# A change to a kernel

A Trainium2 kernel in raw Bass. Each change is traced through the code before it is run; then its result is given, and at the end why.

## The inputs

From the reference program:

~~~python
kernel_name = 'mk_hybrid_d1_jaxref_r8_b95f43'
~~~

The reference program's inputs, by name, type and shape:

~~~text
L0_attn_a_x: float32 [16, 256, 128]
L0_attn_a_Wq: float32 [128, 128]
L0_attn_a_Wk: float32 [128, 128]
L0_attn_a_Wv: float32 [128, 128]
L0_attn_a_Wbeta: float32 [64, 128]
L0_attn_a_bbeta: float32 [64]
L0_attn_a_Wmix: float32 [64, 128]
L0_attn_a_bmix: float32 [64]
L0_attn_a_Wout: float32 [128, 128]
L0_attn_a_bout: float32 [128]
L0_attn_a_ln_g: float32 [128]
L0_attn_a_ln_b: float32 [128]
L0_attn_b_Wq: float32 [128, 128]
L0_attn_b_bq: float32 [128]
L0_attn_b_Wk: float32 [128, 8]
L0_attn_b_bk: float32 [8]
L0_attn_b_Wv: float32 [128, 8]
L0_attn_b_bv: float32 [8]
L0_attn_b_Wo: float32 [128, 128]
L0_attn_b_bo: float32 [128]
L0_ffn_Wg: float32 [8, 128, 512]
L0_ffn_Wu: float32 [8, 128, 512]
L0_ffn_Wd: float32 [8, 512, 128]
~~~

## The kernel

This version passes the check below. Parts that the changes do not touch are left out, as marked.

~~~python
from collections import namedtuple
from contextlib import ExitStack
import numpy as np
import concourse.bass as bass
from concourse import mybir
F32 = mybir.dt.float32
F32R = mybir.dt.float32r
BF16 = mybir.dt.bfloat16
ALU = mybir.AluOpType
ACT = mybir.ActivationFunctionType
AX = mybir.AxisListType
P = 128
NSEQ, SEQ, C = 16, 256, 128
TOK = 512
SUB = TOK // P
NT = NSEQ * SEQ // TOK
SPT = TOK // SEQ
HA, DA, MA = 32, 4, 2
HB, DB = 16, 8
NE, FFN = 8, 512
FC = FFN // P
# ... lines 22 to 24 left out
NG, NJ = 4, 4
# ... lines 26 to 29 left out
HFRING = 3
WRING = 3
def constants():
# ... lines 33 to 56 left out
    for j in range(NJ):
        hi = np.zeros((P, P), np.float32)
        lo = np.zeros((P, P), np.float32)
        for g in range(NG):
            for x in range(DB):
                src = (NJ * g + j) * DB + x
# ... lines 63 to 86 left out
UNIT = NE * FC
TANH = (NT - 1) * UNIT
# ... lines 89 to 92 left out
LAG = 3
# ... lines 94 to 99 left out
BQK_TILE = 4
BQK_SLOT = a_slot(BQK_TILE) + 2
G_FIRST = a_slot(0) - 15
G_LAST = ffn_slot(2 * NT - 1) + UNIT + LAG + 2
# ... lines 104 to 128 stand in the diff
    if key[0] == "back":
        return back_cell(key[1])[2]
# ... lines 131 to 143 stand in the diff
        for name, (r, point, _) in A_CELL.items():
            put(a_slot(t) + r, point, ("a", t, name))
        for name, (r, point, _) in B_CELL.items():
            put(b_slot(t) + r, point, ("b", t, name))
# ... lines 148 to 161 left out
def after(eng, sem, n):
    if n > 0:
        eng.wait_ge(sem, n)
def program(nc, a_x, a_Wq, a_Wk, a_Wv, a_Wbeta, a_bbeta, a_Wmix, a_bmix, a_Wout, a_bout, a_ln_g, a_ln_b,
            b_Wq, b_bq, b_Wk, b_bk, b_Wv, b_bv, b_Wo, b_bo, f_Wg, f_Wu, f_Wd, consts, out):
    ctx = ExitStack()
    with ctx:
        def sb(name, shape, dt=F32):
            return ctx.enter_context(nc.sbuf_tensor(name, shape, dt))
        def sem(name):
            return ctx.enter_context(nc.semaphore(name))
        def sems(prefix, names):
            return namedtuple(prefix, names)(*[sem(f"{prefix}_{n}") for n in names.split()])
        def spread(ap, n):
# ... lines 176 to 191 stand in the diff
            at, w = CPOS[name]
            return CST[:, at:at + w]
        ident = cst("ident")
# ... lines 195 to 206 left out
        MASKB = sb("MASKB", [P, 3, P], BF16)
# ... lines 208 to 220 left out
        W = sb("W", [P, WRING, 2, 3, FFN], F32R)
        XTH = sb("XTH", [P, 2, TOK], F32R)
        XTL = sb("XTL", [P, 2, TOK], F32R)
        SG = sb("SG", [P, 2, TOK])
        HF = sb("HF", [P, HFRING, TOK])
# ... lines 226 to 231 left out
        at = {"now": arena}
# ... lines 233 to 243 left out
        WRAW = here("WRAW", s_at, 6, P)
        WT = here("WT", s_at + 4 * 768, 6, P)
# ... lines 246 to 279 left out
        KST = take("KST", TOK, dt=F32R)
        Q2 = take("Q2", 2, NJ, SEQ, dt=F32R)
        PT = take("PT", 3 * NG, TOK)
# ... lines 283 to 288 left out
        NM = take("NM", 2, 2, HB)
# ... lines 290 to 293 left out
        pr = sems("prep", "wt wtc la ones wb mask wout ba bmix bqkr bqk zero wh wl wld")
# ... lines 295 to 298 left out
        A = sems("a", "proj roped gated valued u_k u_q ex re phi_k phi_q clip scaled beta scan prod0 prod1 num den dp rc wgt rep "
                      "rs ay y xb z zsum zg zb done")
        B = sems("b", "proj roped u_q u_k hi lo v_ready v_used st_ready st_used kst_ready kst_used row_ready row_used nmh nml "
                      "q2_ready q2_used t_ready t_used pv os turn ro o ot otc out biased done")
        F = sems("f", "gate up sil half mul hh hl hlv down ys back done")
# ... lines 304 to 327 left out
        def b_tiles(g):
            return tiles(g, b_slot, -21, 35)
# ... lines 330 to 343 left out
        def consumed(key):
# ... lines 345 to 351 left out
            if kind == "a":
                if name in PROJ:
                    return proj_read(t, name)
                return {"den": (A.dp, t + 1), "rep0": (A.rs, 2 * t + 1), "rep1": (A.rs, 2 * t + 2),
# ... lines 356 to 358 left out
            if name in ("qst0", "qst1", "qst2", "qst3"):
                return B.st_used, NJ * t + int(name[3]) + 1
            if name == "kst":
                return B.kst_used, t + 1
# ... lines 363 to 370 stand in the diff
                    "ot": lambda: (B.otc, n + 1),
                    "out": lambda: (B.done, n + 1)}[name[0]]()
        def raw_load(sp, x):
# ... lines 374 to 384 left out
        def _(sp):
# ... lines 386 to 388 left out
            sp.dma_start(X[:, 0, :, :], x_tok[:, 0]).then_inc(ld.x0, 16)
# ... lines 390 to 396 left out
            sp.dma_start(X[:, 1, :, :], x_tok[:, 1]).then_inc(ld.x1, 16)
            raw_load(sp, 1)
            for n in range(2, NT):
                sp.dma_start(X[:, n, :, :], x_tok[:, n]).then_inc(ld.x, 16)
# ... lines 401 to 417 left out
            for x in range(NE, 2 * NT * NE):
# ... lines 419 to 424 left out
                if x % NE == 4 and x // NE > NT:
                    t = x // NE - NT - 1
                    sp.wait_ge(F.done, NT + t + 1)
                    sp.dma_start(o_tok[:, t], X[:, t, :, :]).then_inc(stored, 16)
            sp.wait_ge(F.done, 2 * NT)
            sp.dma_start(o_tok[:, NT - 1], X[:, NT - 1, :, :]).then_inc(stored, 16)
            sp.wait_ge(stored, 16 * NT)
        @block.gpsimd
        def _(g):
            def norm_rs(s, t, m):
                g.wait_ge(s.mv, SUB * (m + 1))
                after(g, s.rs, m)
                g.tensor_scalar(t.VE[:, :], t.MV[:, :, 1], LN_EPS, None, ALU.add).then_inc(s.ve, 1)
# ... lines 438 to 441 left out
                g.tensor_tensor(t.NM[:, :], t.MV[:, :, 0], t.RSTD[:, :], ALU.mult).then_inc(s.nm, 1)
# ... lines 443 to 518 left out
            def early(slot):
# ... lines 520 to 526 left out
                half = DB // 2
# ... lines 528 to 530 left out
                if slot == first + 1:
                    g.tensor_copy(hd(1)[:, :, 0:half], wq[:, :, half:DB]).then_inc(pr.wb, 1)
                    g.tensor_copy(hd(1)[:, :, half:DB], wq[:, :, 0:half]).then_inc(pr.wb, 1)
                if slot == first + 2:
                    g.tensor_copy(hd(2), spread(WKB[:, :], HB)).then_inc(pr.wb, 1)
                if slot == first + 3:
                    g.tensor_copy(hd(3)[:, :, 0:half], spread(WKB[:, half:DB], HB)).then_inc(pr.wb, 1)
                    g.tensor_copy(hd(3)[:, :, half:DB], spread(WKB[:, 0:half], HB)).then_inc(pr.wb, 1)
# ... lines 539 to 547 left out
                if slot == first + 6:
                    g.wait_ge(ld.masks, 16)
                    for k in range(2):
                        g.tensor_copy(MASKB[:, k, :], MRAW[:, k, :]).then_inc(pr.mask, 1)
                    g.tensor_copy(MASKB[:, 2, :], ident).then_inc(pr.mask, 1)
# ... lines 553 to 556 left out
                if slot == first + 8:
# ... lines 558 to 560 left out
                    g.tensor_copy(br(1)[:, :, 0:half], bq[:, :, half:DB]).then_inc(pr.bqkr, 1)
                    g.tensor_copy(br(1)[:, :, half:DB], bq[:, :, 0:half]).then_inc(pr.bqkr, 1)
                    g.tensor_copy(br(2), spread(BRAW[:, C:], HB)).then_inc(pr.bqkr, 1)
                    g.tensor_copy(br(3)[:, :, 0:half], spread(BRAW[:, C + half:], HB)).then_inc(pr.bqkr, 1)
                    g.tensor_copy(br(3)[:, :, half:DB], spread(BRAW[:, C:C + half], HB)).then_inc(pr.bqkr, 1)
# ... lines 566 to 584 left out
        def _(act):
            def norm_apply(s, t, m, dst, src):
                act.wait_ge(s.nb, m + 1)
                for k in range(SUB):
                    act.activation(dst[:, k, :], src(k), ACT.Identity, bias=t.NB[:, k:k + 1],
                                   scale=t.RSTD[:, k:k + 1]).then_inc(s.xn, 1)
            def gate_act(n):
# ... lines 592 to 600 stand in the diff
                act.activation(HH[:, n % HRING, :], HF[:, n % HFRING, :], ACT.Copy).then_inc(F.hh, 1)
            def evacuate(s):
                act.wait_ge(F.down, UNIT * (s + 1))
                after(act, F.back, s)
                act.activation(YS[:, :], dbank, ACT.Copy, scale=1.0 if s < NT - 1 else 0.5).then_inc(F.ys, 1)
            def ffn_hi(s, bank):
                act.wait_ge(n_f.tp, s + 1)
                after(act, F.up, UNIT * (s - 1))
                act.activation(XTH[:, s % 2, :], bank, ACT.Copy).then_inc(n_f.hi, 1)
            def in_hi(m, bank):
# ... lines 611 to 616 left out
                act.activation(XH[:, :], bank, ACT.Copy).then_inc(n_in.hi, 1)
            def weights_hi(x):
# ... lines 619 to 622 left out
                act.activation(W[:, x % WRING, 0, :, :], WS[:, x % 2, :, :], ACT.Copy).then_inc(pr.wh, 1)
            def side_a(t, r):
# ... lines 625 to 630 left out
                if r in (-7, -5):
# ... lines 632 to 634 left out
                    act.activation(TB[:, m, :], sbank[bank_of(("a", t, f"b{m}"))], ACT.Tanh, bias=BA[:, 0, m:m + 1],
                                   scale=0.5).then_inc(A.gated, 1)
                if r == -4:
                    act.wait_ge(*proj_done(t, "mx"))
                    after(act, A.wgt, t)
                    act.activation(MIX[:, :], sbank[bank_of(("a", t, "mx"))][:, 0:SEQ], ACT.Tanh, bias=BMIXD[:, 1:2],
                                   scale=0.5).then_inc(A.gated, 1)
                if r == -3:
# ... lines 643 to 646 left out
                    act.activation(EX[:, :, :], U[:, :, :], ACT.Exp).then_inc(A.ex, 1)
# ... lines 648 to 650 left out
                if r in (7, 8):
# ... lines 652 to 654 left out
                    act.activation(RS[:, m, :], sbank[bank_of(("a", t, f"rep{m}"))], ACT.Copy).then_inc(A.rs, 1)
# ... lines 656 to 658 left out
                if r == 30:
                    after(act, n_f.tp, t)
                    norm_apply(n_f, TF, t, XNF, lambda k: X[:, t, k, :])
# ... lines 662 to 673 stand in the diff
                    if t < 2:
                        act.wait_ge(A.zsum, NT - 1 + t)
                    norm_apply(n_in, TIN, NT + t, XN[:, t % 2, :, :], lambda k: X[:, t, k, :])
                if r == -18:
                    in_hi(NT + t, sbank[bank_of(("b", t, "turn"))])
                if r in (-5, -4):
# ... lines 680 to 682 left out
                    act.activation(QKH[:, i, :], QK[:, i, :], ACT.Copy).then_inc(B.hi, 1)
                for j, at in enumerate((-3, -2, -2, -1)):
                    if r == at:
                        act.wait_ge(B.st_ready, NJ * t + j + 1)
                        after(act, B.q2_ready, 4 * t)
# ... lines 688 to 709 stand in the diff
                        act.wait_ge(B.ot, n + 1)
                        after(act, B.out, n)
                        act.activation(OT[:, :], sbank[bank_of(("b", t, ("ot", b)))][:, 0:2 * C], ACT.Copy).then_inc(B.otc, 1)
                if r == 32:
                    after(act, n_f.tp, NT + t)
                    norm_apply(n_f, TF, NT + t, XNF, lambda k: X[:, t, k, :])
                if r == 34:
                    ffn_hi(NT + t, sbank[bank_of(("b", t, "fturn"))])
# ... lines 718 to 724 stand in the diff
            act.wait_ge(pr.bmix, 2)
            for slot in range(G_FIRST, G_LAST + 1):
                for s in range(2 * NT):
                    if slot == ffn_slot(s) + UNIT + LAG:
                        evacuate(s)
# ... lines 730 to 735 stand in the diff
                for t, r in a_tiles(slot):
                    side_a(t, r)
                for t, r in b_tiles(slot):
# ... lines 739 to 743 left out
                if slot == a_slot(NT - 1) + 11:
                    act.wait_ge(pr.zero, 2)
                    act.activation(VF[:, :, DB], ONES[:, 0:SUB], ACT.Copy).then_inc(pr.zero, 1)
                if slot == BQK_SLOT + 1:
                    act.wait_ge(pr.bqk, 1)
                    act.activation(BQK[:, :], abank[:, 0:4], ACT.Copy).then_inc(pr.bqk, 1)
        @block.tensor
        def _(pe):
            SQ, SL, SK, SKL, SKONE, SID = 0, 1, 2 * NJ, 2 * NJ + 1, 2 * NJ + 2, 2 * NJ + 3
            def split_product(dst, wh, wl, xh, xl, start=True, stop=True):
                pe.matmul(dst, wh, xh, start=start, stop=False)
                pe.matmul(dst, wh, xl, start=False, stop=False)
                return pe.matmul(dst, wl, xh, start=False, stop=stop)
            def gate(n):
                s, x, cols = n // UNIT, n // FC, slice(n % FC * P, (n % FC + 1) * P)
                if n % UNIT == 0:
# ... lines 760 to 780 stand in the diff
                low_done(pe, n)
                if n % UNIT == 0:
                    after(pe, F.ys, s)
                w = x % WRING
                split_product(dbank, W[:, w, 0, 2, cols], W[:, w, 1, 2, cols], HH[:, n % HRING, :],
                              HL[:, n % HRING, :], start=(n % UNIT == 0),
                              stop=(n % UNIT == UNIT - 1)).then_inc(F.down, 1)
            def turn(s, m, dst, src):
# ... lines 789 to 797 left out
            def project(t, name, dst):
                pe.wait_ge(n_in.lo, t + 1)
                if name == "mx":
                    for b in range(SPT):
                        cols = slice(b * SEQ, (b + 1) * SEQ)
# ... lines 803 to 817 left out
            def denominators(t, dst):
# ... lines 819 to 825 left out
                x.then_inc(A.den, 1)
# ... lines 827 to 832 left out
            def project_z(t, dst):
                pe.wait_ge(A.y, t + 1)
                for k in range(SUB):
                    cols = slice(k * P, (k + 1) * P)
                    x = pe.matmul(dst[:, cols], Y[:, cols], WOUT[:, :], start=True, stop=True)
                x.then_inc(A.z, 1)
            def a_cell(t, name, dst):
# ... lines 840 to 847 left out
                elif name == "z":
                    project_z(t, dst)
                elif name == "fturn":
                    turn(n_f, t, dst, XNF)
            def rows(t, b, i):
                if (b, i) == (0, 0):
                    pe.wait_ge(B.kst_used, t + 1)
# ... lines 855 to 899 stand in the diff
                for g in range(NG):
                    x = pe.matmul(r3(dst[g * RG:(g + 1) * RG, :], 2)[:, :, P:SEQ], VF[:, 2 * b + 1, :],
                                  r3(PT[:, g, z * SEQ:(z + 1) * SEQ], 2), start=False, stop=True,
                                  skip_group_check=True)
                x.then_inc(B.pv, 1)
            def turn_sums(n, a, dst):
                pe.wait_ge(B.os, 2 * (n + 1))
                for j in range(NJ):
                    at = (j % 2) * SEQ + a * P
                    m = pe.transpose(dst[:, j * P:(j + 1) * P], OS[:, j // 2, at:at + P], ident)
                m.then_inc(B.turn, 1)
            def turn_out(n, dst):
# ... lines 912 to 915 left out
                m.then_inc(B.ot, 1)
# ... lines 917 to 932 left out
            def project_b(t, i, dst):
                pe.wait_ge(n_in.lo, NT + t + 1)
                split_product(dst, WBH[:, i, :], WBL[:, i, :], XH[:, :], XL[:, :]).then_inc(B.proj, 1)
# ... lines 936 to 979 left out
            def side(slot, point):
# ... lines 981 to 983 left out
                for key in CELLS.get((slot, point), []):
# ... lines 985 to 989 left out
                    elif key[0] == "a":
                        a_cell(key[1], key[2], dst)
                    else:
                        b_cell(key[1], key[2], dst)
            pe.wait_ge(ld.tables, 16)
            pe.wait_ge(ld.wa, 96)
            for k in range(6):
                w = P if k in (0, 1, 2, 5) else HA * MA
                src = WRAW[0:w, k, :]
# ... lines 999 to 1005 stand in the diff
            pe.wait_ge(pr.la, 19)
            pe.wait_ge(pr.wout, 2)
            pe.wait_ge(pr.ones, 2)
            pe.wait_ge(pr.ba, 2)
            for slot in range(G_FIRST, G_LAST + 1):
                n = unit_of(slot)
                if n is not None:
# ... lines 1013 to 1021 left out
                if slot == BQK_SLOT:
                    pe.wait_ge(pr.bqkr, 6)
                    pe.wait_ge(A.ay, 2 * BQK_TILE)
                    for k in range(4):
                        m = pe.matmul(abank[:, k:k + 1], BQKR[:, k, :], ONES[0:1, 0:1], start=True, stop=True)
                    m.then_inc(pr.bqk, 1)
                if slot == b_slot(0) - 15:
                    pe.wait_ge(ld.sel, 16)
                    pe.wait_ge(ld.bb, 48)
                    pe.wait_ge(pr.mask, 3 + SUB)
                    pe.wait_ge(pr.wb, 10)
                    pe.wait_ge(pr.zero, 3)
# ... lines 1034 to 1040 stand in the diff
                after(v, s.mv, SUB * m)
                for i in range(SUB):
                    v.bn_stats(t.ST[:, i, :], src(i)).then_inc(s.st, 1)
                v.wait_ge(s.st, SUB * (m + 1))
                after(v, s.nm, m)
                for i in range(SUB):
                    v.bn_aggr(t.MV[:, i, :], t.ST[:, i, :]).then_inc(s.mv, 1)
            def norm_lo(s, m, src, hi, lo):
                v.wait_ge(s.hi, m + 1)
                v.tensor_tensor(lo, src, hi.bitcast(F32), ALU.subtract).then_inc(s.lo, 1)
# ... lines 1051 to 1057 stand in the diff
                v.tensor_tensor(HL[:, n % HRING, :], HF[:, n % HFRING, :], HH[:, n % HRING, :].bitcast(F32),
                                ALU.subtract).then_inc(F.hlv, 1)
            def hidden(n):
                low_done(v, n - HFRING)
                gated = SG[:, n % 2, :]
                if n >= TANH:
                    v.wait_ge(F.half, n - TANH + 1)
# ... lines 1065 to 1071 stand in the diff
                v.tensor_tensor(x, x, by_sub(bank), ALU.add).then_inc(F.done, 1)
            def rope_part(t, k, name, table, dst):
                v.wait_ge(*proj_done(t, name))
                after(v, (A.u_k, A.u_q)[k], t)
                after(v, A.y, t)
                v.tensor_tensor(seqs(dst), seqs(sbank[bank_of(("a", t, name))]), spread(cst(table), SPT),
                                ALU.mult).then_inc(A.roped, 1)
            def phi(t, k):
# ... lines 1080 to 1083 left out
                v.scalar_tensor_tensor(KV[:, 4, :] if k == 0 else PQ[:, :], EX[:, k, :], 1.0, U[:, k, :],
                                       ALU.min, ALU.add).then_inc((A.phi_k, A.phi_q)[k], 1)
            def keyed(t, c):
# ... lines 1087 to 1089 left out
                v.tensor_tensor(KV[:, c, :], KV[:, 4, :], sbank[bank_of(("a", t, f"v{c}"))],
                                ALU.mult).then_inc(A.valued, 1)
            def scan(t, m, c):
# ... lines 1093 to 1096 left out
                v.tensor_tensor_scan(S[:, m, c, :], BETA[:, m, :], KV[:, c, :], 0.0, ALU.mult,
                                     ALU.add).then_inc(A.scan, 1)
            def product(t, c):
                v.wait_ge(A.scan, 10 * t + SCANS.index((0, c)) + 1)
                v.wait_ge(A.phi_q, t + 1)
                v.tensor_tensor(S[:, 0, c, :], S[:, 0, c, :], PQ[:, :], ALU.mult).then_inc(A.prod0, 1)
            def weighted(t, m):
# ... lines 1104 to 1106 left out
                v.tensor_tensor(AY[:, m, :], RS[:, m, :], abank, ALU.mult).then_inc(A.ay, 1)
            def side_a(t, r):
# ... lines 1109 to 1137 left out
                if r == 4:
                    v.wait_ge(A.den, t + 1)
                    v.tensor_scalar(DP[:, :], sbank[bank_of(("a", t, "den"))][:, 0:SEQ], DEN_EPS, None,
                                    ALU.add).then_inc(A.dp, 1)
                    v.wait_ge(A.dp, t + 1)
                    v.reciprocal(RC[:, :], DP[:, :]).then_inc(A.rc, 1)
                if r == 5:
                    v.wait_ge(A.rc, t + 1)
                    v.wait_ge(*proj_read(t, "mx"))
                    after(v, A.rep, 2 * t)
                    v.scalar_tensor_tensor(WGT[:, :], MIX[:, :], 1.0, RC[:, :], ALU.add,
                                           ALU.mult).then_inc(A.wgt, 1)
# ... lines 1150 to 1153 left out
                if r == 21:
# ... lines 1155 to 1157 left out
                    v.tensor_tensor(Z[:, :, :], XN[:, t % 2, :, :], by_sub(sbank[bank_of(("a", t, "z"))]),
                                    ALU.add).then_inc(A.zsum, 1)
                if r == 22:
                    v.wait_ge(A.zsum, t + 1)
                    norm_stats(n_z, TZ, t, lambda i: Z[:, i, :])
                if r == 28:
                    v.wait_ge(A.done, t + 1)
# ... lines 1165 to 1180 stand in the diff
                after(v, B.q2_ready, 2 * (n - 1))
                dst = lambda a, r: NMP[:, b, a, :, :].rearrange("p j (g r) -> p g j r", g=NG)[:, :, :, r]
                src = lambda a: NM[:, b, a, :].rearrange("p (g j) -> p g j", g=NG)
                for a in range(2):
                    v.tensor_copy(dst(a, 3 * DB), src(a)).then_inc(B.nmh, 1)
                v.wait_ge(B.nmh, 2 * (n + 1))
                for a in range(2):
                    v.tensor_tensor(dst(a, 3 * DB + 1), src(a), dst(a, 3 * DB).bitcast(F32),
                                    ALU.subtract).then_inc(B.nml, 1)
            def gather_sums(n, a, bank):
                v.wait_ge(B.turn, 2 * n + a + 1)
# ... lines 1192 to 1197 left out
                v.tensor_tensor(OB[:, a, :, :, :], acc[:, :, :, 0:DB], ro, ALU.mult).then_inc(B.o, 1)
            def residual_b(t, b):
                v.wait_ge(B.out, SPT * t + b + 1)
                v.wait_ge(B.biased, t + 1)
                xs = X[:, t, 2 * b:2 * b + 2, :]
                bank = sbank[bank_of(("b", t, ("out", b)))]
                v.tensor_tensor(xs, xs, bank[:, 0:2 * C].rearrange("p (a c) -> p a c", a=2),
                                ALU.add).then_inc(B.done, 1)
            def rope_b(t, k, name, table, dst, bias):
                v.wait_ge(*bproj_done(t, name))
                after(v, (B.u_q, B.u_k)[k], t)
                v.scalar_tensor_tensor(seqs(dst), seqs(sbank[bank_of(("b", t, name))]), bias, spread(cst(table), SPT),
                                       ALU.add, ALU.mult).then_inc(B.roped, 1)
# ... lines 1211 to 1214 left out
            def copy_v(t):
                src = sbank[bank_of(("b", t, "v"))][:, 0:SUB * DB].rearrange("p (s c) -> p s c", s=SUB)
                v.wait_ge(B.v_ready, t + 1)
                after(v, B.pv, 4 * t)
                v.tensor_tensor(VF[:, :, 0:DB], src, spread(BV[:, :], SUB), ALU.add).then_inc(B.v_used, 1)
            def side_b(t, r):
# ... lines 1221 to 1231 left out
                if r == -6:
                    rope_b(t, 1, "k", "cos_b", B1[:, 1, :], BQK[:, 2:3])
                    rope_b(t, 1, "ks", "sin_b", B2[:, 1, :], BQK[:, 3:4])
                if r == -4:
                    copy_v(t)
                    split_b(t, 0)
                if r == -3:
# ... lines 1239 to 1245 stand in the diff
                            gather_sums(n, a, sbank[bank_of(("b", t, ("sums", b, a)))])
                    if r == B_CELL["out", b][0]:
                        residual_b(t, b)
                if r == 30:
                    v.wait_ge(B.done, SPT * (t + 1))
                    norm_stats(n_f, TF, NT + t, lambda i: X[:, t, i, :])
                if r == 34:
                    norm_lo(n_f, NT + t, sbank[bank_of(("b", t, "fturn"))], XTH[:, t % 2, :], XTL[:, t % 2, :])
# ... lines 1254 to 1256 left out
            v.wait_ge(pr.wtc, 6)
# ... lines 1258 to 1265 left out
            for c in range(DA):
                v.tensor_copy(dh(4 + c), spread(hd(2)[:, c, :], DA)).then_inc(pr.la, 1)
            for m in range(MA):
                hm = WT[:, 3, 0:HA * MA].rearrange("p (h m) -> p m h", m=MA)
                v.tensor_copy(dh(8 + m), spread(hm[:, m, :], DA)).then_inc(pr.la, 1)
# ... lines 1271 to 1279 left out
            v.tensor_scalar(WOUT[:, :], WT[:, 5, :], 0.5, None, ALU.mult).then_inc(pr.wout, 1)
            v.wait_ge(pr.ba, 2)
            v.tensor_tensor(BMIXD[:, 0:1], BA[:, 1, 0:1], BA[:, 1, 1:2], ALU.subtract).then_inc(pr.bmix, 1)
            v.wait_ge(pr.bmix, 1)
            v.tensor_scalar(BMIXD[:, 1:2], BMIXD[:, 0:1], cst("sign"), None, ALU.mult).then_inc(pr.bmix, 1)
# ... lines 1285 to 1302 stand in the diff
                    side_b(t, r)
                for s in range(2 * NT):
                    if slot == ffn_slot(s) + back_cell(s)[0]:
                        residual(s, sbank[bank_of(("back", s))])
# ... lines 1307 to 1340 left out
~~~

## The check

Each version is built for the chip and then run in the instruction-level simulator with its race detector on. The run must end, and the outputs must be finite and agree with the reference within bounds. A version can fail by a data race, a semaphore race, a deadlock, NaN or inf, wrong values, a read of memory that it has not written, or a refusal by the build. The simulator fills memory that was never written with NaN and refuses most reads of bytes that still belong to an earlier tile.

## Change 1, to the kernel above

~~~diff
--- before.py
+++ after.py
@@ -104,25 +104,27 @@
 def unit_of(g):
     s = g // UNIT if g < UNIT * NT else (g - GAP) // UNIT if g >= UNIT * NT + GAP else -1
     return UNIT * s + (g - ffn_slot(s)) if 0 <= s < 2 * NT else None
-A_CELL = {"turn": (-12, 2, 2), "k": (-9, 1, 1), "ks": (-8, 1, 2), "b0": (-8, 2, 3), "q": (-7, 1, 1), "qs": (-6, 1, 2),
-          "b1": (-6, 2, 3), "mx": (-5, 1, 1), "v0": (1, 1, 1), "den": (3, 2, 2), "v1": (4, 1, 1), "v2": (6, 0, 1),
-          "rep0": (6, 1, 2), "rep1": (7, 1, 3), "v3": (8, 1, 1), "z": (20, 2, 3), "fturn": (31, 1, 3)}
+A_CELL = {"turn": (-12, 2, 1), "k": (-9, 1, 0), "ks": (-8, 1, 1), "b0": (-8, 2, 2), "q": (-7, 1, 0), "qs": (-6, 1, 1),
+          "b1": (-6, 2, 2), "mx": (-5, 1, 0), "v0": (1, 1, 0), "den": (3, 2, 1), "v1": (4, 1, 0), "v2": (6, 0, 0),
+          "rep0": (6, 1, 1), "rep1": (7, 1, 2), "v3": (8, 1, 0), "z": (20, 2, 2), "fturn": (31, 1, 2)}
 NUM_POINT = ((13, 1), (17, 1))
-B_CELL = {"turn": (-18, 1, 4), "q": (-8, 1, 1), "qs": (-8, 2, 2), "k": (-7, 1, 3), "ks": (-7, 2, 1), "v": (-5, 1, 3),
-          "qst0": (-3, 1, 1), "qst1": (-3, 2, 2), "qst2": (-2, 1, 3), "qst3": (-2, 2, 1), "kst": (-1, 1, 2),
-          ("stack", 0, 0): (7, 1, 0), ("stack", 0, 1): (7, 2, 1), ("stack", 1, 0): (13, 1, 0),
-          ("stack", 1, 1): (13, 2, 1), ("pv", 0, 0): (16, 1, 4), ("pv", 0, 1): (18, 1, 4), ("sums", 0, 0): (20, 1, 4),
-          ("sums", 0, 1): (21, 1, 4), ("pv", 1, 0): (22, 1, 4), ("pv", 1, 1): (24, 1, 4), ("ot", 0): (25, 1, 0),
-          ("out", 0): (26, 1, 0), ("sums", 1, 0): (26, 2, 4), ("sums", 1, 1): (27, 1, 0), ("ot", 1): (28, 1, 4),
-          ("out", 1): (29, 1, 4), "fturn": (33, 1, 4)}
-ROWS_AT = [[0, 2, 4], [6, 8, 10]]
-COLS_AT = [[12, 14, 16], [18, 20, 22]]
+B_CELL = {"turn": (-18, 1, 3), "q": (-8, 2, 0), "qs": (-7, 1, 1), "k": (-7, 2, 2), "ks": (-6, 1, 0), "v": (-5, 1, 1),
+          "qst0": (-3, 1, 0), "qst1": (-3, 2, 1), "qst2": (-2, 1, 2), "qst3": (-2, 2, 0), "kst": (-1, 1, 1),
+          ("stack", 0, 0): (7, 1, 3), ("stack", 0, 1): (9, 1, 3), ("stack", 1, 0): (13, 1, 3),
+          ("stack", 1, 1): (15, 1, 3), ("pv", 0, 0): (16, 2, 3), ("pv", 0, 1): (18, 1, 3), ("sums", 0, 0): (20, 1, 3),
+          ("sums", 0, 1): (21, 1, 3), ("pv", 1, 0): (22, 2, 3), ("pv", 1, 1): (24, 1, 3), ("ot", 0): (25, 1, 3),
+          ("sums", 1, 0): (26, 1, 3), ("out", 0): (27, 2, 2), ("sums", 1, 1): (27, 1, 3), ("ot", 1): (28, 1, 3),
+          ("out", 1): (29, 1, 3), "fturn": (33, 1, 3)}
+ROWS_AT = [[(0, 2), (2, 0), (3, 2), (5, 0)], [(6, 2), (8, 0), (9, 2), (11, 0)]]
+COLS_AT = [[(12, 2), (14, 0), (15, 2), (17, 0)], [(18, 2), (20, 0), (21, 2), (23, 0)]]
 for _b in range(SPT):
-    for _i in range(3):
-        B_CELL["rows", _b, _i] = (ROWS_AT[_b][_i], 2, None)
-        B_CELL["cols", _b, _i] = (COLS_AT[_b][_i], 2, None)
-BACK_CELL = (UNIT + LAG + 1, 2, 3)
-BACK_LATE = (UNIT + LAG + 1, 1, 4)
+    for _i in range(4):
+        B_CELL["rows", _b, _i] = (*ROWS_AT[_b][_i], None)
+        B_CELL["cols", _b, _i] = (*COLS_AT[_b][_i], None)
+BACK_CELL = (UNIT + LAG + 1, 2, 2)
+BACK_LATE = (UNIT + LAG + 1, 1, 3)
+THREES = [[(0, 0), (0, 1), (0, 2)], [(0, 3), (1, 0), (1, 1)], [(1, 2), (1, 3), (2, 0)], [(2, 1), (2, 2), (2, 3)]]
+MAXIMA = [1, 3, 5, 6]
 def back_cell(s):
     return BACK_CELL if s < NT - 2 else BACK_LATE
 def bank_of(key):
@@ -131,13 +133,13 @@
     if key[0] == "a":
         return A_CELL[key[2]][2]
     if key[1:] == (0, "turn"):
-        return 3
+        return 2
     return B_CELL[key[2]][2]
 def side_cells():
     found = {}
     def put(g, point, key):
         bank = bank_of(key)
-        for at in range(4) if bank is None else (bank,):
+        for at in range(3) if bank is None else (bank,):
             assert (g, point, at) not in found, (g, point, at, key)
             found[g, point, at] = key
     for t in range(NT):
@@ -176,16 +178,11 @@
             return bass.AP(ap.tensor, ap.offset, [ap.ap[0], [0, n], ap.ap[1]])
         def r3(ap, n):
             return ap.rearrange("p (a b) -> p a b", a=n)
-        gubank = ctx.enter_context(nc.psum_tensor("gubank", [P, 2, 512], F32))[:, :, :]
-        quad = ctx.enter_context(nc.psum_tensor("quad", [P, 4, 512], F32))[:, :, :]
+        fbank = [ctx.enter_context(nc.psum_tensor(f"bank{i}", [P, 512], F32))[:, :] for i in range(3)]
+        three = ctx.enter_context(nc.psum_tensor("three", [P, 3, 512], F32))[:, :, :]
         dbank = ctx.enter_context(nc.psum_tensor("dbank", [P, 512], F32))[:, :]
         abank = ctx.enter_context(nc.psum_tensor("abank", [P, 512], F32))[:, :]
-        fbank = [gubank[:, 0, :], gubank[:, 1, :], quad[:, 0, :]]
-        sbank = [*[quad[:, i, :] for i in range(4)], abank]
-        def gate_bank(n):
-            return fbank[2 * n % 3] if n < TANH else fbank[0]
-        def up_bank(n):
-            return fbank[(2 * n + 1) % 3] if n < TANH else fbank[1]
+        sbank = [*[three[:, i, :] for i in range(3)], abank]
         X = sb("X", [P, NT, SUB, C])
         CST = sb("CST", [P, C_MASK])
         def cst(name):
@@ -363,8 +360,8 @@
             if name == "v":
                 return B.v_used, t + 1
             n = SPT * t + name[1]
-            return {"rows": lambda: (B.row_used, 6 * n + 2 * name[2] + 2),
-                    "cols": lambda: (B.t_used, 6 * n + 2 * name[2] + 2),
+            return {"rows": lambda: (B.row_used, 6 * n + MAXIMA[name[2]]),
+                    "cols": lambda: (B.t_used, 4 * n + name[2] + 1),
                     "stack": lambda: (B.q2_used, 2 * n + name[2] + 1),
                     "pv": lambda: (B.os, 2 * n + name[2] + 1),
                     "sums": lambda: (B.o, 2 * n + name[2] + 1),
@@ -592,9 +589,9 @@
                 act.wait_ge(F.gate, n + 1)
                 after(act, F.mul, n - 1)
                 if n < TANH:
-                    act.activation(SG[:, n % 2, :], gate_bank(n), ACT.Silu).then_inc(F.sil, 1)
+                    act.activation(SG[:, n % 2, :], fbank[2 * n % 3], ACT.Silu).then_inc(F.sil, 1)
                 else:
-                    act.activation(SG[:, n % 2, :], gate_bank(n), ACT.Tanh, scale=0.5).then_inc(F.sil, 1)
+                    act.activation(SG[:, n % 2, :], fbank[2 * n % 3], ACT.Tanh, scale=0.5).then_inc(F.sil, 1)
             def hidden_hi(n):
                 act.wait_ge(F.mul, n + 1)
                 after(act, F.down, n - HRING + 1)
@@ -662,12 +659,9 @@
                 if r == 32:
                     ffn_hi(t, sbank[bank_of(("a", t, "fturn"))])
             def exps(n, i):
-                for h in range(2):
-                    act.wait_ge(B.t_ready, 6 * n + 2 * i + h + 1)
-                    after(act, B.pv, 2 * (n - 1) + 1 if i == 1 else 2 * n)
-                    at = NG * i + 2 * h
-                    act.activation(PT[:, at:at + 2, :], quad[:, 2 * h:2 * h + 2, :], ACT.Exp,
-                                   scale=DB ** -0.5).then_inc(B.t_used, 1)
+                act.wait_ge(B.t_ready, 4 * n + i + 1)
+                after(act, B.pv, 2 * n)
+                act.activation(PT[:, 3 * i:3 * i + 3, :], three, ACT.Exp, scale=DB ** -0.5).then_inc(B.t_used, 1)
             def side_b(t, r):
                 if r == -19:
                     after(act, n_in.tp, NT + t)
@@ -688,22 +682,19 @@
                         act.activation(QST[:, j, :], sbank[bank_of(("b", t, f"qst{j}"))], ACT.Copy).then_inc(B.st_used, 1)
                 if r == -1:
                     act.wait_ge(B.kst_ready, t + 1)
-                    after(act, B.t_ready, 12 * t)
+                    after(act, B.t_ready, 8 * t)
                     act.activation(KST[:, :], sbank[bank_of(("b", t, "kst"))], ACT.Copy).then_inc(B.kst_used, 1)
                 for b in range(SPT):
                     n = SPT * t + b
-                    for i in range(3):
-                        if r == COLS_AT[b][i] + 1:
-                            exps(n, i)
                     for z in range(2):
-                        if r == B_CELL["pv", b, z][0] + 1:
+                        if r == B_CELL["pv", b, z][0] + (B_CELL["pv", b, z][1] == 2):
                             act.wait_ge(B.pv, 2 * n + z + 1)
                             after(act, B.turn, 2 * n)
                             act.activation(OS[:, z, :], abank, ACT.Copy).then_inc(B.os, 1)
                     for h in range(2):
                         if r == B_CELL["stack", b, h][0]:
                             act.wait_ge(B.q2_ready, 2 * n + h + 1)
-                            after(act, B.t_ready, 6 * (n - 1))
+                            after(act, B.t_ready, 4 * (n - 1))
                             act.activation(Q2[:, b, 2 * h:2 * h + 2, :], r3(sbank[bank_of(("b", t, ("stack", b, h)))], 2),
                                            ACT.Copy).then_inc(B.q2_used, 1)
                     if r == B_CELL["ot", b][0]:
@@ -718,7 +709,7 @@
             for k in range(6):
                 w = P if k in (0, 1, 2, 5) else HA * MA
                 act.wait_ge(pr.wt, k + 1)
-                act.activation(WT[:, k, 0:w], [*fbank[0:2], *sbank][k][:, 0:w], ACT.Copy).then_inc(pr.wtc, 1)
+                act.activation(WT[:, k, 0:w], [*fbank, dbank, *sbank][k][:, 0:w], ACT.Copy).then_inc(pr.wtc, 1)
             act.wait_ge(pr.ba, 1)
             act.activation(BA[:, :, :], abank[:, 0:2 * MA].rearrange("p (a m) -> p a m", a=2), ACT.Copy,
                            scale=0.5).then_inc(pr.ba, 1)
@@ -730,6 +721,11 @@
                 n = unit_of(slot)
                 if n is not None:
                     gate_act(n)
+                for t, r in b_tiles(slot):
+                    for b in range(SPT):
+                        for i, (at, point) in enumerate(COLS_AT[b]):
+                            if r == at + (point == 2):
+                                exps(SPT * t + b, i)
                 n = unit_of(slot - 1)
                 if n is not None:
                     hidden_hi(n)
@@ -760,21 +756,16 @@
                     pe.wait_ge(n_f.lo, s + 1)
                 if n % FC == 0:
                     w_ready(pe, x)
-                if n > TANH:
-                    pe.wait_ge(F.half, n - TANH)
-                else:
-                    after(pe, F.mul, n if n == TANH else n - 1)
+                after(pe, F.mul, n - 1)
                 w = x % WRING
-                split_product(gate_bank(n), W[:, w, 0, 0, cols], W[:, w, 1, 0, cols], XTH[:, s % 2, :],
+                split_product(fbank[2 * n % 3], W[:, w, 0, 0, cols], W[:, w, 1, 0, cols], XTH[:, s % 2, :],
                               XTL[:, s % 2, :]).then_inc(F.gate, 1)
             def up(n):
                 s, x, cols = n // UNIT, n // FC, slice(n % FC * P, (n % FC + 1) * P)
-                if n > TANH:
-                    pe.wait_ge(F.mul, n)
-                else:
-                    after(pe, F.sil, n)
+                after(pe, F.sil, n)
+                after(pe, F.half, n - TANH)
                 w = x % WRING
-                split_product(up_bank(n), W[:, w, 0, 1, cols], W[:, w, 1, 1, cols], XTH[:, s % 2, :],
+                split_product(fbank[(2 * n + 1) % 3], W[:, w, 0, 1, cols], W[:, w, 1, 1, cols], XTH[:, s % 2, :],
                               XTL[:, s % 2, :]).then_inc(F.up, 1)
             def down(n):
                 s, x, cols = n // UNIT, n // FC, slice(n % FC * P, (n % FC + 1) * P)
@@ -855,45 +846,41 @@
                     pe.wait_ge(B.st_used, NJ * (t + 1))
                 q = [QST[g * RG:(g + 1) * RG, :, b * SEQ:(b + 1) * SEQ] for g in range(NG)]
                 ks = [KST[g * RG:(g + 1) * RG, b * SEQ:(b + 1) * SEQ] for g in range(NG)]
-                if i == 0:
-                    for j in range(NJ):
-                        for g in range(NG):
-                            pe.matmul(quad[:, g, j * P:(j + 1) * P], q[g][:, j, 0:P], ks[g][:, 0:P], start=(j == 0),
+                for at in range(0, 2 * SEQ, P):
+                    for x, (part, g) in enumerate(THREES[i]):
+                        if part == 0:
+                            pe.matmul(three[:, x, at:at + P], q[g][:, at // P, 0:P], ks[g][:, 0:P], start=(at == 0),
                                       stop=False, skip_group_check=True)
-                else:
-                    for j in range(2):
-                        for g in range(NG):
-                            pe.matmul(quad[:, g, j * SEQ:(j + 1) * SEQ], q[g][:, 2 * (i - 1) + j, P:SEQ], ks[g],
-                                      start=(j == 0), stop=False, skip_group_check=True)
-                for h in range(2):
-                    for g in (2 * h, 2 * h + 1):
-                        if i == 0:
-                            m = pe.matmul(r3(quad[:, g, :], NJ), MASKB[:, 2, :], spread(MASKB[:, 0, :], NJ),
-                                          start=False, stop=True, skip_group_check=True)
-                        else:
-                            m = pe.matmul(r3(quad[:, g, :], 2)[:, :, P:SEQ], MASKB[:, 2, :], spread(MASKB[:, 0, :], 2),
-                                          start=False, stop=True, skip_group_check=True)
-                    m.then_inc(B.row_ready, 1)
+                        elif at % SEQ == 0:
+                            pe.matmul(three[:, x, at:at + SEQ], q[g][:, 2 * (part - 1) + at // SEQ, P:SEQ], ks[g],
+                                      start=(at == 0), stop=False, skip_group_check=True)
+                for x, (part, g) in enumerate(THREES[i]):
+                    if part == 0:
+                        m = pe.matmul(r3(three[:, x, :], NJ), MASKB[:, 2, :], spread(MASKB[:, 0, :], NJ),
+                                      start=False, stop=True, skip_group_check=True)
+                    else:
+                        m = pe.matmul(r3(three[:, x, :], 2)[:, :, P:SEQ], MASKB[:, 2, :], spread(MASKB[:, 0, :], 2),
+                                      start=False, stop=True, skip_group_check=True)
+                m.then_inc(B.row_ready, 1)
             def cols(t, b, i):
                 n = SPT * t + b
                 if i == 0:
                     pe.wait_ge(B.q2_used, 2 * (n + 1))
-                for g in range(NG):
+                for x, (part, g) in enumerate(THREES[i]):
                     rg = slice(g * RG, (g + 1) * RG)
-                    key = KST[rg, b * SEQ + P:(b + 1) * SEQ] if i == 0 else KST[rg, b * SEQ:b * SEQ + P]
-                    q2 = Q2[rg, b, :, P:SEQ] if i == 0 else Q2[rg, b, 2 * (i - 1):2 * i, :]
-                    pe.matmul(quad[:, g, :], key, q2, start=True, stop=False, skip_group_check=True)
-                for h in range(2):
-                    for g in (2 * h, 2 * h + 1):
-                        if i == 0:
-                            m = pe.matmul(r3(quad[:, g, :], NJ), MASKB[:, 2, :], spread(MASKB[:, 1, :], NJ),
-                                          start=False, stop=True, skip_group_check=True)
-                        else:
-                            m = pe.matmul(r3(quad[:, g, :], 2)[:, :, 0:P], MASKB[:, 2, :], spread(MASKB[:, 1, :], 2),
-                                          start=False, stop=True, skip_group_check=True)
-                    m.then_inc(B.t_ready, 1)
+                    key = KST[rg, b * SEQ + P:(b + 1) * SEQ] if part == 0 else KST[rg, b * SEQ:b * SEQ + P]
+                    q2 = Q2[rg, b, :, P:SEQ] if part == 0 else Q2[rg, b, 2 * (part - 1):2 * part, :]
+                    pe.matmul(three[:, x, :], key, q2, start=True, stop=False, skip_group_check=True)
+                for x, (part, g) in enumerate(THREES[i]):
+                    if part == 0:
+                        m = pe.matmul(r3(three[:, x, :], NJ), MASKB[:, 2, :], spread(MASKB[:, 1, :], NJ),
+                                      start=False, stop=True, skip_group_check=True)
+                    else:
+                        m = pe.matmul(r3(three[:, x, :], 2)[:, :, 0:P], MASKB[:, 2, :], spread(MASKB[:, 1, :], 2),
+                                      start=False, stop=True, skip_group_check=True)
+                m.then_inc(B.t_ready, 1)
             def values(n, b, z, dst):
-                pe.wait_ge(B.t_used, 6 * n + 2 * z + 4)
+                pe.wait_ge(B.t_used, 4 * n + z + 3)
                 for g in range(NG):
                     pe.matmul(dst[g * RG:(g + 1) * RG, :], VF[:, 2 * b, :], PT[:, NG * (z + 1) + g, :],
                               start=True, stop=False, skip_group_check=True)
@@ -999,7 +986,7 @@
                 if k == 5:
                     pe.wait_ge(pr.wout, 1)
                     src = LA[:, 0, :]
-                pe.transpose([*fbank[0:2], *sbank][k][:, 0:w], src, ident[0:w, 0:w]).then_inc(pr.wt, 1)
+                pe.transpose([*fbank, dbank, *sbank][k][:, 0:w], src, ident[0:w, 0:w]).then_inc(pr.wt, 1)
             pe.wait_ge(ld.ba, 80)
             pe.matmul(abank[:, 0:2 * MA], cst("rep_0")[0:HA, :], BAH[:, :, :].rearrange("h a m -> h (a m)"),
                       start=True, stop=True).then_inc(pr.ba, 1)
@@ -1034,7 +1021,6 @@
                     pe.wait_ge(pr.bqk, 2)
                 if slot == b_slot(0) - 1:
                     pe.wait_ge(A.ay, 2 * NT)
-                    pe.wait_ge(F.sil, TANH)
         @block.vector
         def _(v):
             def norm_stats(s, t, m, src):
@@ -1051,7 +1037,7 @@
             def gated_half(n):
                 gated = SG[:, n % 2, :]
                 v.wait_ge(F.sil, n + 1)
-                v.scalar_tensor_tensor(gated, gated, 1.0, gate_bank(n), ALU.add, ALU.mult).then_inc(F.half, 1)
+                v.scalar_tensor_tensor(gated, gated, 1.0, fbank[2 * n % 3], ALU.add, ALU.mult).then_inc(F.half, 1)
             def hidden_lo(n):
                 v.wait_ge(F.hh, n + 1)
                 after(v, F.down, n - HRING + 1)
@@ -1065,7 +1051,7 @@
                 else:
                     v.wait_ge(F.sil, n + 1)
                 v.wait_ge(F.up, n + 1)
-                v.tensor_tensor(HF[:, n % HFRING, :], gated, up_bank(n), ALU.mult).then_inc(F.mul, 1)
+                v.tensor_tensor(HF[:, n % HFRING, :], gated, fbank[(2 * n + 1) % 3], ALU.mult).then_inc(F.mul, 1)
             def residual(s, bank):
                 v.wait_ge(F.back, s + 1)
                 x = X[:, s % NT, :, :]
@@ -1165,16 +1151,29 @@
                     norm_stats(n_f, TF, t, lambda i: X[:, t, i, :])
                 if r == 32:
                     norm_lo(n_f, t, sbank[bank_of(("a", t, "fturn"))], XTH[:, t % 2, :], XTL[:, t % 2, :])
-            def maxima(n, b, i, h):
+            def maxima(n, b, i):
                 after(v, B.nml, 2 * (n - 1))
-                v.wait_ge(B.row_ready, 6 * n + 2 * i + h + 1)
-                src = quad[:, 2 * h:2 * h + 2, :]
-                if i == 0:
-                    dst, src = NM[:, b, 0, 8 * h:8 * (h + 1)], src.rearrange("p x (j c) -> p (x j) c", j=NJ)
-                else:
-                    dst = r3(NM[:, b, 1, 8 * h:8 * (h + 1)], 2)[:, :, 2 * (i - 1):2 * i]
-                    src = src.rearrange("p x (j c) -> p x j c", j=2)
-                v.tensor_reduce(dst, src, AX.X, ALU.max, negate=True).then_inc(B.row_used, 1)
+                v.wait_ge(B.row_ready, 4 * n + i + 1)
+                x = 0
+                for part in range(3):
+                    gs = [g for at, g in THREES[i] if at == part]
+                    if not gs:
+                        continue
+                    src = three[:, x:x + len(gs), :]
+                    x += len(gs)
+                    heads = slice(NJ * gs[0], NJ * (gs[-1] + 1))
+                    if part == 0:
+                        dst, src = NM[:, b, 0, heads], src.rearrange("p x (j c) -> p (x j) c", j=NJ)
+                    else:
+                        dst = r3(NM[:, b, 1, heads], len(gs))[:, :, 2 * (part - 1):2 * part]
+                        src = src.rearrange("p x (j c) -> p x j c", j=2)
+                    v.tensor_reduce(dst, src, AX.X, ALU.max, negate=True).then_inc(B.row_used, 1)
+            def new_maxima(slot, point):
+                for t, r in b_tiles(slot):
+                    for b in range(SPT):
+                        for i, at in enumerate(ROWS_AT[b]):
+                            if at == (r - (point == 2), point):
+                                maxima(SPT * t + b, b, i)
             def split_maxima(t, b):
                 n = SPT * t + b
                 v.wait_ge(B.row_used, 6 * (n + 1))
@@ -1239,7 +1238,7 @@
                     split_b(t, 1)
                 for b in range(SPT):
                     n = SPT * t + b
-                    if r == ROWS_AT[b][2] + 2:
+                    if r == ROWS_AT[b][3][0] + 1:
                         split_maxima(t, b)
                     for a in range(2):
                         if r == B_CELL["sums", b, a][0] + (b == 1 and a == 0):
@@ -1285,18 +1284,15 @@
             v.wait_ge(pr.la, 19)
             for slot in range(G_FIRST, G_LAST + 1):
                 n = unit_of(slot)
+                new_maxima(slot, 2)
                 if n is not None and n >= TANH:
                     gated_half(n)
+                new_maxima(slot, 0)
                 old = unit_of(slot - 2)
                 if old is not None and not on_pool(old):
                     hidden_lo(old)
                 if n is not None:
                     hidden(n)
-                for t, r in b_tiles(slot):
-                    for b in range(SPT):
-                        for i, at in enumerate(ROWS_AT[b]):
-                            if r in (at, at + 1):
-                                maxima(SPT * t + b, b, i, r - at)
                 for t, r in a_tiles(slot):
                     side_a(t, r)
                 for t, r in b_tiles(slot):
~~~

### Trace

1. The diff, in order.
- Cell tables: `A_CELL` and `B_CELL` banks renumbered. `rows` and `cols` now have four passes at points 0 and 2, `THREES` and `MAXIMA` are new, and `("out", 0)` moves to (27, 2, 2).
- `bank_of`, `side_cells`: first turn in bank 2; bank-less cells cover 3 banks.
- PSUM: `fbank` of three tensors, `three`, `dbank`, `abank`; `sbank` has four entries.
- `consumed`: new counts for `rows` and `cols`.
- ACT: `gate_act` banks, `exps`, KST and Q2 waits, `pv` evacuation slot, WT list, `exps` moved in the slot loop.
- PE: `gate`/`up` waits and banks, `rows`, `cols`, `values`, the WT list, and a dropped `F.sil` wait.
- DVE: `gated_half`/`hidden` banks, `maxima`, `new_maxima` placed twice, and the `split_maxima` slot.

2. PSUM space: 3 + 3 + 1 + 1 = 8 banks of 2 KiB, which is the whole 16 KiB per partition the Trainium skill's PSUM page gives. `[*fbank, dbank, *sbank][k]` for k = 0..5 yields fbank 0, 1, 2, dbank, three 0, three 1. PE and ACT use the same list. Closed.

3. Does the three-bank gate/up rotation hold in the tanh range? `gate(n)` uses position 2n, last used at 2n-3, which is `up(n-2)`. Its reader is `hidden(n-2)`, and `after(pe, F.mul, n - 1)` covers it. `up(n)` uses 2n+1, last used at 2n-2, which is `gate(n-1)`. Its readers are the activation (`F.sil` >= n) and `gated_half(n-1)` (`F.half` >= n-TANH). At n = TANH the latter is 0; at TANH+1 it is 1. These two waits also replace what the old fixed banks needed, including the dropped `F.sil, TANH`, since `fbank` no longer shares a bank with the side cells. Closed.

4. `rows`/`maxima` counts. Pass 0 holds part 0 of g = 0..2, so one reduction. Pass 1 holds (0,3),(1,0),(1,1), so two. Pass 2 holds (1,2),(1,3),(2,0), so two. Pass 3 has one. The running sums are 1, 3, 5, 6, equal to `MAXIMA`, and `split_maxima` waits for 6(n+1). Destination for pass 1, part 1: heads 0..7 of `NM[:, b, 1]`, viewed as 2 groups of 4, columns 0:2. The source is `p x j c` with x = 2, j = 2. Shapes agree. `rows` keeps one `start` per bank at `at == 0`, and the rest have `start=False`.

5. `cols`/`exps` counts. `B.t_ready` and `B.t_used` now rise by 4 per n. `consumed` gives 4n+i+1. PT index 3i+x equals 4*part+g, so `values` z = 0 needs PT 0..7, written by passes 0..2, which is 4n+3. z = 1 needs PT 0..3 and 8..11, which is 4n+4. `after(act, B.pv, 2 * n)` guards the overwrite of PT. KST's `8 * t` is two n of four. Q2's `4 * (n - 1)` covers n-2, the former user of that half. Agree.

6. Does ACT block PE around these passes? `cols` at (12,2) is taken by `exps` at r = 13, `cols` at (14,0) by r = 14, (15,2) by 16 and (17,0) by 17. `pv(0,0)` at (16,2) needs three `exps`, the third at r = 16. Its evacuation is at r = 17, before `pv(0,1)` at (18,1). For b = 1, `exps` at r = 19 waits `B.pv` 2, posted from (18,1). No cycle shows.

7. `maxima` order: `rows` at (0,2) is taken at r = 1 by `new_maxima(slot, 2)`, and (2,0) at r = 2 by `new_maxima(slot, 0)`. `split_maxima` falls at r = 6 and r = 12, before `stack` at (7,1) and (13,1). In order.

8. Next, the tail cells: `("sums", 1, 0): (26, 1, 3)`, `("out", 0): (27, 2, 2)`, `("sums", 1, 1): (27, 1, 3)`. Formerly `out 0` stood at (26,1) in bank 0, and the two sums were in banks 4 and 0. Both sums now share abank with no other point between (26,1) and (27,1), since no `A_CELL` uses bank 3, and `back` cells in bank 3 stand only at point 1. The PE order is sums(1,0), then sums(1,1) at (27,1), then out 0 at (27,2).

9. Who frees bank 3 for sums(1,1)? `"sums": lambda: (B.o, 2 * n + name[2] + 1)`. For t = 0, n = 1, a = 0 this is `B.o` >= 3. That is posted by `gather_sums(1, 0)`. On DVE its condition is `r == B_CELL["sums", b, a][0] + (b == 1 and a == 0)`, so r = 26 + 1 = 27.

10. What precedes it on DVE at r = 27? The loop is `for b in range(SPT)`. For b = 0, neither gather matches (r = 20 and 21), and then `if r == B_CELL["out", b][0]` is 27 == 27, so `residual_b(0, 0)` runs. It does `v.wait_ge(B.out, SPT * t + b + 1)`, which is `B.out` >= 1. Only after that does b = 1 reach `gather_sums(1, 0)`. The printed lines from the loop head through `residual_b` are contiguous, so nothing intervenes.

11. Who posts `B.out` = 1? PE's `out 0` at (27, point 2), behind sums(1,1) at (27, point 1) on PE's queue. The Trainium skill's PSUM page calls VectorE's queue strict FIFO, and its TensorE page keeps matmuls in program order. So DVE waits for `B.out` before posting `B.o` = 3, and PE waits for `B.o` >= 3 before reaching the matmul that posts `B.out`. The cycle closes on the first b tile, whatever the timing. Before the change, out 0 stood at (26,1) and its residual at r = 26, so the cycle did not exist.

12. Is the PE wait certain? The body of `side` that applies `consumed` to a bank's former occupant is in lines left out. `consumed` carries an entry for exactly this handover. Were no wait applied, sums(1,1) would overwrite abank before the gather of sums(1,0) reads it, wrong values instead.

13. Remaining places: `ks` at (-6,1) is read by DVE at r = -6, and `v` at (-5,1) by r = -4. `OT` is reused only after `B.out`. Two `stack` halves now share bank 3 at (7,1) and (9,1), each consumed by ACT in its own slot. Nothing there precedes the fault.

14. Weighing: banks, counts and operands close. The DVE order at r = 27 against PE's order at slot 27 does not. The forecast is a mutual wait between PE and DVE in the first b tile, on every schedule, with wrong values the only alternative if the omitted wait were missing.

Verdict before the run: it deadlocks (chance of passing: 5 in 100).

### Result

The version deadlocked.

~~~text
DeadlockException: Deadlock detected!
simulate(): machine quiescent with 5 timeline(s) still parked — deadlock:
  Core 0: PE waits for DVE, DVE waits for PE.
  Core 0: PE is stuck at I-10857 (EventSemaphore, just before kernel.py:896): b_o (Sem219) is 2 and must be >= 3. DVE I-19798 (TensorTensor, kernel.py:1197) would add 1, but comes 4 instructions after I-19792, where DVE is stuck; 29 more instructions would add to it.
  Core 0: DVE is stuck at I-19792 (EventSemaphore, just before kernel.py:1203): b_out (Sem222) is 0 and must be >= 1. PE I-10869 (Matmult, kernel.py:908) would add 1, but comes 10 instructions after I-10857, where PE is stuck; 15 more instructions would add to it.
  Core 0: SP is stuck at I-315 (DMACopy, kernel.py:421): f_down (Sem233) is 248 and must be >= 252. PE I-10865 (Matmult, kernel.py:752) would add 1, but comes 7 instructions after I-10857, where PE is stuck; 263 more instructions would add to it.
  Core 0: PL is stuck at I-1285 (EventSemaphore, just before kernel.py:434): nf_mv (Sem155) is 32 and must be >= 36. DVE I-19851 (BNStatsAggregate, kernel.py:1033) would add 1, but comes 37 instructions after I-19792, where DVE is stuck; 31 more instructions would add to it.
  Core 0: ACT is stuck at I-4250 (EventSemaphore, just before kernel.py:594): f_gate (Sem225) is 252 and must be >= 253. PE I-10874 (Matmult, kernel.py:752) would add 1, but comes 14 instructions after I-10857, where PE is stuck; 259 more instructions would add to it.
~~~

## Trying a fix

Step 11 found the cycle: PE needs b_o 3 for sums(1,1), while DVE waits in residual_b for b_out 1 before the gather that posts it. Step 9's stale term `(b == 1 and a == 0)` suited sums(1,0) at (26,2); at (26,1) its gather belongs in r = 26.

~~~diff
--- before.py
+++ after.py
@@ -1242,5 +1242,5 @@
                         split_maxima(t, b)
                     for a in range(2):
-                        if r == B_CELL["sums", b, a][0] + (b == 1 and a == 0):
+                        if r == B_CELL["sums", b, a][0]:
                             gather_sums(n, a, sbank[bank_of(("b", t, ("sums", b, a)))])
                     if r == B_CELL["out", b][0]:
~~~

The gather of sums(1,0) then runs at r = 26, behind PE's (26,1), and posts b_o 3 before DVE waits for b_out at r = 27. PE passes sums(1,1) and reaches out 0. No count or operand changes. turn_out(0), at (25,1), should already have read OB, and sums(1,0) needs only ACT's earlier copies. The risk is a later fault that this early stop hid, such as values or a race among later tiles. Chance of passing: 85 in 100.

The patched version passed the check.

The run confirms that gathering sums(1,0) in its own slot ends the mutual wait, and that no fault hidden behind it shows in the simulator; the patched version was not run on a chip. The patch cures the fault by posting the increment earlier, adds no wait, and keeps the whole change. DVE may now wait at r = 26 for PE's (26, 1). That `turn_out(0)` has read `OB` by then rested on left-out lines.

## Why change 1 failed

The deciding rule is in the code: each wait stands ahead of the other's increment on an in-order queue, so neither engine can reach what the other needs. Before the change the first sequence's `out` cell at (26, 1) stood ahead of its residual and of the late gather, and the two second-sequence sums used different banks. The Trainium skill's debugging page lists unsatisfiable waits as a hang cause, so a chip would hang too.

The trace in hindsight. The forecast of a deadlock was right. Steps 9 to 11 decided it and hold; the message gives both counts and the first b tile. Step 12 rested on left-out lines, the body of `side` that applies `consumed`; the message settles it, since PE is stuck on `b_o` just ahead of a transpose of the sums. The wrong values that step 12 named as the alternative did not occur. The patched version passed with only the gather's slot changed, which bears out step 9's part in the cycle.

To carry over. When a change moves a cell later in the producer's order, or puts two cells into one bank, check whether the consumer engine waits for a later cell before it frees the bank that an earlier cell needs.
